# A change to a kernel

A Trainium2 kernel in raw Bass. Each change is traced through the code before it is run; then its result is given, and at the end why.

## The inputs

From the reference program:

~~~python
kernel_name = 'mk_xattn_ffn_d2_seqx_r4_875f87'
~~~

The reference program's inputs, by name, type and shape:

~~~text
x: float32 [8, 256, 256]
ctx_1024: float32 [8, 256, 256]
mask_BxSxS2_bf0: bool [8, 256, 256]
L0_xattn_Wq: float32 [256, 256]
L0_xattn_Wk: float32 [256, 256]
L0_xattn_Wv: float32 [256, 256]
L0_xattn_Wout: float32 [256, 256]
L0_xattn_b_out: float32 [256]
L0_ffn_Wg: float32 [256, 16]
L0_ffn_bg: float32 [16]
L0_ffn_bias: float32 [16]
L0_ffn_W1: float32 [16, 256, 512]
L0_ffn_b1: float32 [16, 512]
L0_ffn_W2: float32 [16, 512, 256]
L0_ffn_b2: float32 [16, 256]
L1_xattn_Wq: float32 [256, 256]
L1_xattn_bq: float32 [256]
L1_xattn_Wk: float32 [256, 256]
L1_xattn_bk: float32 [256]
L1_xattn_Wv: float32 [256, 256]
L1_xattn_bv: float32 [256]
L1_xattn_Wo: float32 [256, 256]
L1_xattn_bo: float32 [256]
L1_ffn_ln_g: float32 [256]
L1_ffn_ln_b: float32 [256]
L1_ffn_Wr: float32 [256, 7]
L1_ffn_W1: float32 [7, 256, 1024]
L1_ffn_W3: float32 [7, 256, 1024]
L1_ffn_W2: float32 [7, 1024, 256]
L1_ffn_W1s: float32 [256, 1024]
L1_ffn_W3s: float32 [256, 1024]
L1_ffn_W2s: float32 [1024, 256]
~~~

## The kernel

This version passes the check below. Parts that the changes do not touch are left out, as marked.

~~~python
from contextlib import ExitStack, contextmanager
import numpy as np
import concourse.bass as bass
from concourse import mybir
F32 = mybir.dt.float32
F32R = mybir.dt.float32r
BF16 = mybir.dt.bfloat16
I32 = mybir.dt.int32
U32 = mybir.dt.uint32
U8 = mybir.dt.uint8
ALU = mybir.AluOpType
ACT = mybir.ActivationFunctionType
AX = mybir.AxisListType
P = 128
B, S, D = 8, 256, 256
T = B * S
NT = T // P
TPB = S // P
DC = D // P
H = 16
# ... lines 21 to 68 left out
    m["before"] = sb("before", [P, P])
# ... lines 70 to 96 left out
def load_stack(eng, stack, j, parts_dram, w, n, loaded, only=range(PARTS)):
# ... lines 98 to 108 left out
def attend_block(nc, m, layer, W, parts_dram, vals, fill, ctxT, x=None, masks=None, ye=None, constants=False, ahead=None):
# ... lines 110 to 113 left out
    with ctx:
# ... lines 115 to 152 left out
        if ye is not None:
# ... lines 154 to 186 left out
        AHEAD = 2 * H
        FEED, NORM = 2, 3
# ... lines 189 to 212 left out
        def normed_ahead(n):
            return not isinstance(n, int) or n + NORM < B
        def batches(eng, batch):
            batch(0, 0, 0, True, False)
            with eng.Fori(0, (B - NORM - 1) // 2) as i:
                batch(2 * i + 1, 1, i, False, False)
                batch(2 * i + 2, 0, i + 1, False, False)
            for n in range(B - NORM, B):
# ... lines 221 to 235 left out
        def split(eng, f, w):
            j, at = f % 2, KINDS.index(w)
            whole, r, pt = full[:, j, at], rest[:, at], parts[:, j, at]
            eng.wait_ge(taken[w], f + 1)
            if f >= 2:
                eng.wait_ge(parts_stored[j], 16 * len(KINDS) * (f // 2))
            first = eng.tensor_copy(pt[:, 0], whole)
            eng.drain()
            eng.tensor_tensor(r, whole, pt[:, 0], ALU.subtract)
            eng.drain()
            second = eng.tensor_copy(pt[:, 1], r)
            eng.drain()
            third = eng.tensor_tensor(pt[:, 2], r, pt[:, 1], ALU.subtract)
            if f == 0 and w == 0:
                first.then_inc(piece_ready, 1)
                second.then_inc(piece_ready, 1)
            third.then_inc(parts_ready[w], 1)
# ... lines 253 to 258 left out
            eng.tensor_tensor(shut[:, :, f], shut[:, :, f], later[:], ALU.add).then_inc(shut_ready, 1)
        def rows_back(eng, f):
            for loaded in back_loaded:
                eng.wait_ge(loaded, 16 * TPB * (f + 1))
        def stats_at(f, ring, t):
            return NT + ring[0] * TPB + t if ring else f * TPB + t
        def root(eng, f, n):
            def of(ap, lo=f * TPB):
                return ap[:, lo:lo + n * TPB]
            y, nh, b, a, off = of(rstd), of(spread), of(bits), of(near), of(offset)
            at = stats_at(f, (f % 2,) if ye is not None and f >= NORM else None, 0)
            mean, var = of(mean_var[:, :, 0], at), of(mean_var[:, :, 1], at)
            eng.tensor_scalar(nh, var, LN_EPS, None, ALU.add)
            eng.drain()
            eng.tensor_copy(b, nh.bitcast(I32))
            eng.tensor_scalar(nh, nh, -0.5, None, ALU.mult)
            eng.drain()
            eng.tensor_scalar(y.bitcast(I32), b, -0.5, float(MAGIC), ALU.mult, ALU.add)
            for _ in range(3):
                eng.drain()
                eng.tensor_tensor(a, y, y, ALU.mult)
                eng.drain()
                eng.tensor_tensor(a, a, nh, ALU.mult)
                eng.drain()
                eng.tensor_scalar(a, a, 1.5, None, ALU.add)
                eng.drain()
                eng.tensor_tensor(y, y, a, ALU.mult)
            eng.drain()
            eng.tensor_tensor(a, mean, y, ALU.mult)
            eng.drain()
            return eng.tensor_scalar(off, a, -1.0, None, ALU.mult)
        @block.sync
        def _(sp):
            def load_context(f):
                if f >= 2:
                    sp.wait_ge(v_made, f - 1)
                sp.dma_start(cst[:, f % 2], ctxT.rearrange("(c p) t -> p c t", p=P)[:, :, f * S:(f + 1) * S]).then_inc(ctx_loaded[f % 2], 16)
            def load_x(part):
                tiles = (slice(0, TPB), slice(TPB, NORM * TPB), slice(NORM * TPB, NT))[part]
                sp.dma_start(m["xres"][:, tiles], x[:, tiles]).then_inc(x_loaded[part], 16)
            def load_matrix(dst, name, loaded):
                sp.dma_start(dst[:], W[name].rearrange("(c p) n -> p c n", p=P)).then_inc(loaded, 16)
            def load_flags(part):
                some = (slice(0, FEED * TPB * S), slice(FEED * TPB * S, B * TPB * S))[part]
                for w in range(2):
                    sp.dma_start(flags[:, w, some], masks[:, w, some]).then_inc(flags_loaded[part], 16)
            if x is not None:
                load_x(0)
                load_context(0)
                load_matrix(wk, "Wk", wk_loaded)
                load_matrix(wq, "Wq", wq_loaded)
                load_matrix(wv, "Wv", wv_loaded)
                load_x(1)
                if causal:
                    load_flags(0)
# ... lines 314 to 319 stand in the diff
            def store(f, i, w):
                sp.wait_ge(parts_ready[w], f + 1)
                store_parts(sp, parts_dram, w, f, parts[:, f % 2, i], parts_stored[f % 2])
            def store_and_load(f, i, w):
                store(f, i, w)
                sp.wait_ge(parts_stored[f], 16 * (i + 1))
                load_stack(sp, stacks[w], f, parts_dram, w, f, stacks_loaded[f])
            def first_queries():
                for part in range(PARTS):
                    sp.wait_ge(piece_ready if part < PARTS - 1 else parts_ready[0], part + 1 if part < PARTS - 1 else 1)
                    dst = parts_dram[0, 0, part].rearrange("c p s -> p c s")
                    sp.dma_start(dst, parts[:, 0, KINDS.index(0), part]).then_inc(pieces_stored[part], 16)
                for part in range(PARTS):
                    sp.wait_ge(pieces_stored[part], 16)
                    load_stack(sp, qs, 0, parts_dram, 0, 0, stacks_loaded[0], (part,))
                sp.sem_inc(parts_stored[0], 16)
            if ye is not None:
# ... lines 337 to 344 stand in the diff
            load_context(1 + FEED)
            if causal:
                load_flags(1)
            for f in range(FEED, B):
                j = f % 2
                for i, w in enumerate(KINDS):
                    store(f, i, w)
                sp.wait_ge(scoredT, (f + 1) * H)
                if f + FEED < B:
                    load_context(f + FEED)
                sp.wait_ge(parts_stored[j], 16 * len(KINDS) * (f // 2 + 1))
                for w in KINDS:
                    load_stack(sp, stacks[w], j, parts_dram, w, f, stacks_loaded[j])
        @block.gpsimd
        def _(pool):
            zero_parts = [buf.rearrange("r d -> (r d)").rearrange("(p f) -> p f", p=P) for buf in fill]
            def clear_rows(n):
# ... lines 362 to 369 stand in the diff
                            pool.wait_ge(back_loaded[c], 16 * (f * TPB + t))
                        pool.indirect_dma_start(back[:, f, t, c], None, ye, bass.IndirectOffsetOnAxis(ap=at, axis=0)).then_inc(back_loaded[c], 16)
            def arrived(f):
                rows_back(pool, f)
                pool.sem_inc(rows_here, 1)
            def values(n):
                pool.wait_ge(v_taken, n + 1)
                if n >= 2:
                    pool.wait_ge(valued, (n - 1) * NG + 2)
                for t in range(TPB):
                    to = v[:, n % 2, t, :, 0:DK]
                    if biased:
                        last = pool.tensor_tensor(to, vals[:, n * TPB + t], bvb[:].rearrange("p (h d) -> p h d", h=H), ALU.add)
                    else:
                        last = pool.tensor_copy(to, vals[:, n * TPB + t])
                last.then_inc(v_ready, 1)
            def join_bias(f):
                pool.wait_ge(h_ready, f + 1)
                xt = m["xres"][:, f * TPB:(f + 1) * TPB]
                pool.tensor_tensor(xt, xt, bo[:].unsqueeze(1).to_broadcast([P, TPB, D]), ALU.add).then_inc(bo_joined, 1)
            if ye is not None:
                for f in range(NORM):
                    gather(f)
            if constants:
                pool.memset(m["ident"][:], 0.0)
                pool.drain()
                pool.affine_select(out=m["ident"][:], in_=m["ident"][:], compare_op=ALU.not_equal, fill=1.0,
                                   base=0, pattern=[[-1, P]], channel_multiplier=1).then_inc(ident_ready, 1)
                pool.memset(m["minus"][:], 0.0)
                for part in range(2):
                    pool.drain()
                    last = pool.affine_select(out=m["minus"][:], in_=m["minus"][:], compare_op=ALU.not_equal, fill=-1.0,
                                              base=-(KS + part * G), pattern=[[-1, G], [0, S]], channel_multiplier=1)
                last.then_inc(minus_ready, 1)
                pool.tensor_copy(m["identb"][:], m["ident"][:]).then_inc(identb_ready, 1)
            if causal:
                pool.memset(later[:], 0.0)
                pool.drain()
                for t in range(TPB):
                    pool.affine_select(out=later[:, 0, t], in_=later[:, 0, t], compare_op=ALU.is_ge, fill=MASKED,
                                       base=t * P, pattern=[[-1, S]], channel_multiplier=1)
                    last = pool.affine_select(out=later[:, 1, t], in_=later[:, 1, t], compare_op=ALU.is_ge, fill=MASKED,
                                              base=-t * P, pattern=[[1, S]], channel_multiplier=-1)
                last.then_inc(later_ready, 1)
            if ye is None:
                pool.memset(v[:], 1.0)
            if constants:
                pool.memset(m["ones"][:], 1.0)
                pool.memset(m["before"][:], 1.0)
                pool.drain()
                pool.affine_select(out=m["before"][:], in_=m["before"][:], compare_op=ALU.is_gt, fill=0.0,
                                   base=0, pattern=[[1, P]], channel_multiplier=-1)
            pool.drain()
            if ye is not None:
                pool.wait_ge(ahead["loaded"], ahead["count"])
# ... lines 425 to 433 stand in the diff
            if ahead is None:
                pool.wait_ge(bo_loaded, 16)
# ... lines 436 to 452 stand in the diff
                if fed(n):
                    split(pool, f, 0)
                    if causal:
                        close(pool, f)
                clear_rows(n)
            if fill:
                pool.wait_ge(zeros_stored, 16 * len(fill) * B)
        @block.vector
        def _(dve):
            lead(dve, reduced, RING)
            lead(dve, normed, 2)
            lead(dve, out_taken, 1)
            def combine(f, t, c):
                xt = xres_tile(f, t)
                dve.scalar_tensor_tensor(out=xt, in0=back[:, bass.ds(f, 1), t, c, :].rearrange("p a d -> p (a d)"),
                                         scalar=m["gate"][:, c, bass.ds(f * TPB + t, 1)], in1=xt, op0=ALU.mult, op1=ALU.add)
            def moments(f, t, ring=None):
                dve.bn_stats(row_stats[:, stats_at(f, ring, t), :], xres_tile(f, t))
            def averages(f, ring=None):
                for t in range(TPB):
                    last = dve.bn_aggr(mean_var[:, stats_at(f, ring, t), :], row_stats[:, stats_at(f, ring, t), :])
                return last
            def reduce(at, u):
                qt, x0, heads = UNITS[u]
                dve.wait_ge(scored, ready(group(at) * NU + u))
                src = ps[:, unit_bank(at, u), :].rearrange("p (h k) -> p h k", h=heads)[:, :, 0:keys(qt)]
                dve.tensor_reduce(tops_at(at[3])[:, qt, x0:x0 + heads], src, AX.X, ALU.max).then_inc(reduced, 1)
            def tops(at):
                g = at[3]
                tp, pt = tops_at(g), top_parts[:, g % 2]
                floor = FLOOR if causal else -3e38
                dve.drain()
                dve.tensor_scalar(pt[:, :, 0], tp, floor, None, ALU.max)
                dve.drain()
                dve.scalar_tensor_tensor(out=pt[:, :, 1], in0=tp, scalar=floor, in1=pt[:, :, 0], op0=ALU.max, op1=ALU.subtract).then_inc(top_ready, 1)
            def normalize(at):
                n, j, r, g = at
                dve.wait_ge(o_turned, ready(group(at)))
                sums, dst = by_query(at)[:, :, :, DK], share[:, g % 2]
                if causal:
                    dve.tensor_scalar(dst, sums, 1e-30, None, ALU.max)
                    dve.drain()
                    dve.reciprocal(dst, dst)
                else:
                    dve.reciprocal(dst, sums)
                dve.drain()
                dve.tensor_tensor(on[:, j, :, g * G:(g + 1) * G, :], by_query(at)[:, :, :, 0:DK],
                                  dst.unsqueeze(3).to_broadcast([P, TPB, G, DK]), ALU.mult).then_inc(normed, 1)
            def residual(n):
                dve.wait_ge(bo_joined, n + 1)
                dve.wait_ge(out_made, n + 1)
                xt = m["xres"][:, bass.ds(n * TPB, TPB), :]
                dve.tensor_tensor(xt, xt, ps[:, XB, :].rearrange("p (t d) -> p t d", t=TPB), ALU.add).then_inc(out_taken, 1)
            def statistics(n, t):
# ... lines 507 to 517 left out
            def batch(n, j, r, first, last):
                f = n + NORM
                gathered = ye is not None and normed_ahead(n)
                for g in range(NG):
                    at = (n, j, r, g)
                    more, started = not (last and g == NG - 1), not (first and g == 0)
                    for u in range(NU):
                        if g == 0 and u == 0 and gathered:
                            dve.wait_ge(rows_here, f + 2 - NORM)
# ... lines 527 to 538 left out
                        if g in (0, 1) and first and ye is None:
                            if g == 0 and u == 0:
                                dve.wait_ge(x_loaded[2], 16)
                            for i in range(2 * (g * NU + u), min(2 * (g * NU + u + 1), (B - NORM) * TPB)):
                                moments(NORM + i // TPB, i % TPB)
# ... lines 544 to 552 left out
                    if g == 2 and first and ye is None:
                        set_keys(1)
                    if g == 1 and gathered:
                        dve.drain()
                        averages(f, (1 - j,)).then_inc(spread_ready, 1)
                    if g == 1 and first and ye is None:
                        dve.drain()
                        for i in range(NORM, B):
                            closing = averages(i)
                        closing.then_inc(spread_ready, 1)
                    if g == 3 and not first:
                        aggregate(n - 1)
            def prepare(f, n, k):
                for i in range(f, f + n):
                    if ye is not None:
                        rows_back(dve, i)
                        for c in range(2):
                            if c:
                                dve.drain()
                            for t in range(TPB):
                                combine(i, t, c)
                        dve.drain()
                    else:
                        dve.wait_ge(x_loaded[i > 0], 16)
                    for t in range(TPB):
                        moments(i, t)
                dve.drain()
                for i in range(f, f + n):
                    averages(i)
                dve.drain()
                some = slice(f * TPB, (f + n) * TPB)
                dve.tensor_scalar(spread[:, some], mean_var[:, some, 1], LN_EPS, None, ALU.add).then_inc(var_ready, 1)
                dve.wait_ge(root_made, k)
                dve.reciprocal(rstd[:, some], rstd[:, some])
                dve.drain()
                dve.scalar_tensor_tensor(out=offset[:, some], in0=mean_var[:, some, 0], scalar=-1.0, in1=rstd[:, some],
                                         op0=ALU.mult, op1=ALU.mult).then_inc(root_ready, 1)
            if ye is not None:
                dve.memset(v[:], 1.0).then_inc(v_cleared, 1)
                set_keys(0)
                set_keys(1)
                split(dve, 0, 1)
                prepare(0, 1, 1)
                split(dve, 1, 1)
                split(dve, 0, 0)
                prepare(1, 1, 2)
                prepare(NORM - 1, 1, 3)
            else:
                prepare(0, 1, 1)
                split(dve, 0, 1)
                prepare(1, NORM - 1, 2)
                split(dve, 0, 0)
                if constants:
                    dve.wait_ge(minus_ready, 1)
                set_keys(0)
                if causal:
# ... lines 609 to 618 stand in the diff
            dve.drain()
            for t in range(TPB):
                statistics(B - 1, t)
            aggregate(B - 1)
        @block.scalar
        def _(act):
            lead(act, exped, RING)
            def norm_rows(f, j, t):
                if t == 0:
                    if ye is not None:
                        act.wait_ge(root_ready, f + 1)
                    elif isinstance(f, int):
                        act.wait_ge(root_ready, (1, 2, 2, 3)[min(f, NORM)])
                    else:
                        act.wait_ge(root_ready, 3)
                    if not (isinstance(f, int) and f < 2):
                        act.wait_ge(h_turned, f - 1)
                i = bass.ds(f * TPB + t, 1)
                last = act.activation(h[:, j, t, :], xres_tile(f, t), ACT.Identity, scale=rstd[:, i], bias=offset[:, i])
                if t == TPB - 1:
                    last.then_inc(h_ready, 1)
            def take_turned(f, j):
                act.wait_ge(h_turned, f + 1)
                if not (isinstance(f, int) and f < 2):
                    act.wait_ge(made[0], f - 1)
                act.activation(hT[:, j].rearrange("p c s -> p (c s)"), ps[:, place(f, OB), :], ACT.Copy).then_inc(hT_ready, 1)
            def take_whole(f, j, w):
                bank, to = place(f, (TB, SB)[w]), full[:, j, KINDS.index(w)]
                act.wait_ge(made[w], f + 1)
                if not (isinstance(f, int) and f < 2):
                    act.wait_ge(parts_ready[w], f - 1)
                if biased:
                    for c in range(DC):
                        last = act.activation(to[:, c, :], ps[:, bank, c * S:(c + 1) * S], ACT.Identity, bias=bias[:, w, c:c + 1])
                else:
                    last = act.activation(to.rearrange("p c s -> p (c s)"), ps[:, bank, :], ACT.Copy)
                last.then_inc(taken[w], 1)
            def take_values(f):
                act.wait_ge(v_made, f + 1)
                act.activation(vals[:, bass.ds(f * TPB, TPB), :, :],
                               ps[:, place(f, OB), :].rearrange("p (t h d) -> p t h d", t=TPB, h=H), ACT.Copy).then_inc(v_taken, 1)
            def take(at):
                g = at[3]
                act.wait_ge(valued, ready(group(at), 2))
                act.wait_ge(normed, free(group(at)))
                act.activation(o[:, g % 2], ps[:, OB + g % 2, 0:S], ACT.Copy).then_inc(o_ready, 1)
            def take_all(n):
                act.wait_ge(all_turned, n + 1)
                act.activation(oT[:].rearrange("p c s -> p (c s)"), ps[:, XB, :], ACT.Copy).then_inc(all_taken, 1)
            def take_unit(n, j, slot):
                kind, f = TAKEN.get(slot), n + FEED
                if kind is None or not comes(n, kind):
                    return
                if kind == "k":
# ... lines 673 to 681 left out
            def batch(n, j, r, first, last):
                for g in range(NG):
# ... lines 684 to 690 left out
                    for x0 in range(G):
                        slot = g * G + x0
                        take_unit(n, j, slot)
                        act.wait_ge(scoredT, ready(n * H + slot, AHEAD))
# ... lines 695 to 701 left out
            if ye is not None:
# ... lines 703 to 708 left out
            for f in range(FEED):
                if ye is None:
# ... lines 711 to 715 left out
                if f == 0:
                    square_root(1, 1 if ye is not None else NORM - 1, 2)
                if ye is None:
                    take_values(f)
            if ye is not None:
                square_root(NORM - 1, 1, 3)
# ... lines 722 to 726 left out
        def _(pe):
            lead(pe, valued, 2)
            lead(pe, scoredT, AHEAD)
# ... lines 730 to 782 left out
            def scoreT(at, x0):
# ... lines 784 to 787 left out
                if x0 == 0 and g == 0:
                    pe.wait_ge(keys_set, 1 if ye is None and isinstance(n, int) and n == 0 else 2)
# ... lines 790 to 896 left out
            if ye is not None:
# ... lines 898 to 902 left out
            for f in range(FEED):
                if ye is None:
# ... lines 905 to 913 left out
                if ye is None:
# ... lines 915 to 923 left out
            if constants:
                pe.wait_ge(identb_ready, 1)
            for u in range(NU):
                score((0, 0, 0, 0), u)
            batches(pe, batch)
            ended = (B - 1, 1, None, NG - 1)
            value(ended)
            turn_o(ended)
            pe.wait_ge(out_taken, B)
            turn_all(B - 1, 1)
            for t in range(TPB):
                project(B - 1, t)
def route_block(nc, m, layer, E, a, hall, shared=None, biases=None, rows=None, W=None, ctxT=None, ahead=None):
    ctx = ExitStack()
    with ctx:
        def sb(name, shape, dt=F32):
            return ctx.enter_context(nc.sbuf_tensor(f"{name}_r{layer}", shape, dt))
        signal = ctx.enter_context(signals(nc, m["resting"]))
        def sem(name):
            return signal(f"{name}_r{layer}")
        def sems(name, n=2):
            return [sem(f"{name}{j}") for j in range(n)]
        capped = layer == 1
        N2 = 2 * NT
        wr = sb("wr", [P, DC, E])
        bias = sb("bias", [P, 2, E])
        lng = sb("lng", [P, 2, D])
        hn = sb("hn", [P, B, TPB, D]) if capped else None
        hT = sb("hT", [P, 2, DC, S])
        logits = sb("logits", [P, NT, E])
        left = sb("left", [P, NT, E])
        fall = sb("fall", [P, E])
        rise = sb("rise", [P, E])
        steps = sb("steps", [P, NT])
        upto = sb("upto", [P, E, E])
        blocks = sb("blocks", [P, NB0])
        best = sb("best", [P, 2, NT])
        key = sb("key", [P, NT, E])
        keymax = sb("keymax", [P, NT])
        pick = sb("pick", [P, 2, NT, E])
        upto_tile = sb("upto_tile", [P, 2, NT, E])
        work = sb("work", [P, N2, E])
        load = sb("load", [P, E])
        full = sb("full", [P, E, NT])
        nblk = sb("nblk", [P, E])
        cum = sb("cum", [P, E, E])
        last_blk = sb("last_blk", [P, E])
        base = sb("base", [P, E])
        past = sb("past", [P, NB0, E])
        owner = sb("owner", [P, NB0])
        pos = sb("pos", [P, N2])
        home = sb("home", [P, N2])
        kept = sb("kept", [P, N2])
        slotf = sb("slotf", [P, N2])
# ... lines 978 to 984 stand in the diff
        h_ready, turned, hT_ready = sem("h_ready"), sems("turned"), sems("hT_ready")
        rows_stored = sem("rows_stored")
        logits_made = sems("logits_made")
        gap_ready, gap_exp = sem("gap_ready"), sem("gap_exp")
        logits_taken, picked = sem("logits_taken"), sem("picked")
        totals_made, ranks_made = sem("totals_made"), sem("ranks_made")
        block = ctx.enter_context(nc.Block())
        loads = 16 * 3
        @block.sync
        def _(sp):
            sp.dma_start(wr[:], a["Wr" if capped else "Wg"].rearrange("(c p) e -> p c e", p=P)).then_inc(w_loaded, 16)
            for x, name in enumerate(("ln_g", "ln_b") if capped else ("bg", "bias")):
                dst = lng if capped else bias
                sp.dma_start(dst[:, x, :], a[name].partition_broadcast(P)).then_inc(w_loaded, 16)
            if biases:
                b1, b2, b_loaded = biases
                sp.dma_start(b1[:], a["b1"]).then_inc(b_loaded, 16)
                sp.dma_start(b2[:].rearrange("p e d -> p (e d)"), a["b2"].rearrange("e d -> (e d)").partition_broadcast(P)).then_inc(b_loaded, 16)
                for n in range(B):
                    sp.wait_ge(h_ready, n + 1)
                    sp.dma_start(rows[n * S:(n + 1) * S, :].rearrange("(t p) d -> p t d", p=P),
                                 hall[:, n * TPB:(n + 1) * TPB]).then_inc(rows_stored, 16)
                loaded = ahead["loaded"]
                for name in ("Wk", "Wv", "Wq", "Wo"):
                    sp.dma_start(ahead[name.lower()][:], W[name].rearrange("(c p) n -> p c n", p=P)).then_inc(loaded, 16)
                for w, name in enumerate(("bq", "bk")):
                    sp.dma_start(ahead["bias"][:, w], W[name].rearrange("(c p) -> p c", p=P), allow_slow_non_contiguous=True).then_inc(loaded, 16)
                for name in ("bo", "bv"):
                    sp.dma_start(ahead["bo" if name == "bo" else "bvb"][:], W[name].partition_broadcast(P)).then_inc(loaded, 16)
                for j in range(2):
                    sp.dma_start(ahead["cst"][:, j], ctxT.rearrange("(c p) t -> p c t", p=P)[:, :, j * S:(j + 1) * S]).then_inc(loaded, 16)
                sp.wait_ge(rows_stored, 16 * B)
            if shared:
                sw, sw_loaded = shared
                sp.dma_start(sw[:], a["W_1"][0].rearrange("f p n -> p f n")).then_inc(sw_loaded, 16)
        @block.gpsimd
        def _(pool):
            def small(out, pattern, base=0, channel=0):
                return pool.iota(out, pattern=pattern, base=base, channel_multiplier=channel,
                                 allow_small_or_imprecise_dtypes=True)
            small(fall[:], [[-1, E]], base=E)
            small(rise[:], [[1, E]])
            small(steps[:], [[P, NT]])
            small(blocks[:], [[1, NB0]])
            small(upto[:], [[-1, E], [1, E]])
            pool.drain()
            pool.tensor_scalar(upto[:], upto[:], 0.0, None, ALU.is_le).then_inc(const_ready, 1)
            if not capped:
                small(m["count"][:], [[1, P]])
                small(m["token"][:], [[P, NT]], channel=1)
        @block.scalar
        def _(act):
            rstd_steps_scalar(act, m, var_ready, root_ready)
            for n in range(B):
                i, j = n // 2, n % 2
                act.wait_ge(turned[j], i + 1)
                if i:
                    act.wait_ge(logits_made[j], i)
# ... lines 1043 to 1046 left out
        def _(pe):
# ... lines 1048 to 1057 left out
            ranks = ps[:, RB, 0:N2 * E].rearrange("p (c t e) -> p c t e", c=2, t=NT)
            def rank(q):
                pe.wait_ge(picked, q + 1)
                lo, hi = q * TQ, (q + 1) * TQ
                pe.matmul(ranks[:, :, lo:hi], m["before"][:], pick[:, :, lo:hi], start=q == 0, stop=False, skip_group_check=True)
                lo = max(lo, 1)
                pe.matmul(ranks[:, :, lo:hi], m["ones"][:], upto_tile[:, :, lo - 1:hi - 1], start=False, stop=True, skip_group_check=True)
            turn(0)
            for n in range(B):
                i, j = n // 2, n % 2
                if n + 1 < B:
                    turn(n + 1)
                pe.wait_ge(hT_ready[j], i + 1)
                q = n // BQ
                if q >= 2:
                    pe.wait_ge(logits_taken, q - 1)
                for t in range(TPB):
                    at = (n % BQ * TPB + t) * E
                    for c in range(DC):
                        last = pe.matmul(ps[:, LB + q % 2, at:at + E], hT[:, j, c, t * P:(t + 1) * P], wr[:, c, :], start=c == 0, stop=c == DC - 1)
                last.then_inc(logits_made[j], 1)
                if n % BQ == BQ - 1 and q:
                    rank(q - 1)
            pe.wait_ge(picked, QUARTERS)
            for c in range(2):
                last = pe.matmul(ps[:, CB, 0:E], m["ones"][:], upto_tile[:, c, NT - 1], start=c == 0, stop=c == 1)
            last.then_inc(totals_made, 1)
            rank(QUARTERS - 1)
            pe.matmul(ranks[:, 1], m["ones"][:], upto_tile[:, 0, NT - 1].unsqueeze(1).to_broadcast([P, NT, E]),
                      start=False, stop=True, skip_group_check=True).then_inc(ranks_made, 1)
        @block.vector
        def _(dve):
            rstd_steps_vector(dve, m, var_ready, root_ready)
            dve.wait_ge(w_loaded, loads)
            dve.wait_ge(const_ready, 1)
            if not capped:
                dve.tensor_tensor(bias[:, 0], bias[:, 0], bias[:, 1], ALU.add)
                dve.drain()
            def norm(n):
                for t in range(TPB):
                    k = n * TPB + t
                    last = dve.tensor_scalar(hn[:, n, t, :] if capped else hall[:, k], m["xres"][:, k], m["mv"][:, k:k + 1, 0], m["rstd"][:, k:k + 1],
                                             ALU.subtract, ALU.mult)
                if capped:
                    dve.drain()
                    dve.tensor_tensor(hn[:, n], hn[:, n], lng[:, 0].unsqueeze(1).to_broadcast([P, TPB, D]), ALU.mult)
                    dve.drain()
                    last = dve.tensor_tensor(hall[:, n * TPB:(n + 1) * TPB], hn[:, n], lng[:, 1].unsqueeze(1).to_broadcast([P, TPB, D]), ALU.add)
                last.then_inc(h_ready, 1)
            def then(ins):
                dve.drain()
            def pick_two(q):
                tiles = slice(q * TQ, (q + 1) * TQ)
                def over_tiles(ap):
                    return ap.unsqueeze(1).to_broadcast([P, TQ, E])
# ... lines 1113 to 1119 stand in the diff
                else:
                    dve.tensor_tensor(logits[:, tiles], made, over_tiles(bias[:, 0]), ALU.add).then_inc(logits_taken, 1)
                dve.drain()
                src = logits
                for c in range(2):
                    then(dve.tensor_reduce(best[:, c, tiles], src[:, tiles], AX.X, ALU.max))
                    then(dve.tensor_tensor(key[:, tiles], src[:, tiles], over_experts(best[:, c, tiles]), ALU.is_equal))
                    then(dve.tensor_tensor(key[:, tiles], key[:, tiles], over_tiles(fall[:]), ALU.mult))
                    then(dve.tensor_reduce(keymax[:, tiles], key[:, tiles], AX.X, ALU.max))
                    then(dve.tensor_tensor(pick[:, c, tiles], over_tiles(fall[:]), over_experts(keymax[:, tiles]), ALU.is_equal))
                    if c == 0:
                        then(dve.scalar_tensor_tensor(out=left[:, tiles], in0=pick[:, 0, tiles], scalar=MASKED, in1=logits[:, tiles],
                                                      op0=ALU.mult, op1=ALU.add))
                        src = left
                gap = dve.tensor_tensor(e2[:, tiles], best[:, 1, tiles], best[:, 0, tiles], ALU.subtract)
                if q == QUARTERS - 1:
                    gap.then_inc(gap_ready, 1)
                for t in range(q * TQ, (q + 1) * TQ):
                    if t:
                        last = dve.tensor_tensor(upto_tile[:, :, t], upto_tile[:, :, t - 1], pick[:, :, t], ALU.add)
                    else:
                        last = dve.tensor_copy(upto_tile[:, :, t], pick[:, :, t])
                    if t < (q + 1) * TQ - 1:
# ... lines 1143 to 1149 stand in the diff
                    for n in range((q + AHEAD) * BQ, (q + AHEAD + 1) * BQ):
                        norm(n)
                pick_two(q)
            def over_all(ap):
                return ap.unsqueeze(1).to_broadcast([P, N2, E])
            picks = pick[:].rearrange("p c t e -> p (c t) e")
            if capped:
                dve.tensor_tensor(work[:], over_all(rise[:]), picks, ALU.mult)
                dve.drain()
                then(dve.tensor_reduce(home[:], work[:], AX.X, ALU.add))
            else:
                dve.wait_ge(totals_made, 1)
                then(dve.tensor_copy(load[:], ps[:, CB, 0:E]))
                then(dve.tensor_tensor(full[:], load[:].unsqueeze(2).to_broadcast([P, E, NT]), steps[:].unsqueeze(1).to_broadcast([P, E, NT]), ALU.is_gt))
                then(dve.tensor_reduce(nblk[:], full[:], AX.X, ALU.add))
                then(dve.tensor_tensor(cum[:], nblk[:].unsqueeze(1).to_broadcast([P, E, E]), upto[:], ALU.mult))
                then(dve.tensor_reduce(last_blk[:], cum[:], AX.X, ALU.add))
                then(dve.tensor_tensor(base[:], last_blk[:], nblk[:], ALU.subtract))
                then(dve.tensor_scalar(base[:], base[:], float(P), None, ALU.mult))
            dve.wait_ge(gap_exp, 1)
            then(dve.tensor_scalar(m["gate"][:, 0], e2[:], 1.0, None, ALU.add))
            then(dve.reciprocal(m["gate"][:, 0], m["gate"][:, 0]))
            then(dve.tensor_tensor(m["gate"][:, 1], m["gate"][:, 0], e2[:], ALU.mult))
            dve.wait_ge(ranks_made, 1)
            ranks = ps[:, RB, 0:N2 * E].rearrange("p (n e) -> p n e", n=N2)
            if capped:
                then(dve.tensor_tensor(work[:], ranks, picks, ALU.mult))
                then(dve.tensor_reduce(pos[:], work[:], AX.X, ALU.add))
                then(dve.tensor_scalar(kept[:], pos[:], float(CAP), None, ALU.is_lt))
                then(dve.scalar_tensor_tensor(out=slotf[:], in0=home[:], scalar=float(CAP), in1=pos[:], op0=ALU.mult, op1=ALU.add))
                gates = m["gate"][:].rearrange("p c t -> p (c t)")
                then(dve.tensor_tensor(gates, gates, kept[:], ALU.mult))
                then(dve.tensor_tensor(home[:], slotf[:], kept[:], ALU.mult))
                dve.tensor_copy(m["slot_back"][:].rearrange("p c t -> p (c t)"), home[:])
                then(dve.tensor_scalar(kept[:], kept[:], -OUT_OF_RANGE, OUT_OF_RANGE, ALU.mult, ALU.add))
                then(dve.tensor_tensor(slotf[:], slotf[:], kept[:], ALU.add))
                dve.tensor_copy(m["slot"][:].rearrange("p c t -> p (c t)"), slotf[:])
            else:
                then(dve.tensor_tensor(work[:], ranks, over_all(base[:]), ALU.add))
                then(dve.tensor_tensor(work[:], work[:], picks, ALU.mult))
                then(dve.tensor_reduce(pos[:], work[:], AX.X, ALU.add))
                dve.tensor_copy(m["slot_back"][:].rearrange("p c t -> p (c t)"), pos[:])
                dve.tensor_copy(m["place"][:], pos[:])
                then(dve.tensor_tensor(past[:], last_blk[:].unsqueeze(1).to_broadcast([P, NB0, E]), blocks[:].unsqueeze(2).to_broadcast([P, NB0, E]), ALU.is_le))
                then(dve.tensor_reduce(owner[:], past[:], AX.X, ALU.add))
                then(dve.tensor_scalar(owner[:], owner[:], float(E - 1), None, ALU.min))
                dve.tensor_copy(m["block_expert"][:], owner[:])
def experts0_block(nc, m, a, rows, ye, b1, b2, b_loaded):
    ctx = ExitStack()
    with ctx:
        def sb(name, shape, dt=F32):
            return ctx.enter_context(nc.sbuf_tensor(f"{name}_e0", shape, dt))
        signal = ctx.enter_context(signals(nc, m["resting"]))
        def sem(name):
# ... lines 1204 to 1255 left out
        def _(act):
# ... lines 1257 to 1267 left out
            def store(i, j):
                n = RING * i + j
                act.wait_ge(y_ready, ready(n, 2))
                act.dma_start(ye[bass.ds(n * P, P), :], y[:, j]).then_inc(y_stored[j], 16)
# ... lines 1272 to 1375 left out
def experts1_block(nc, m, a, hall, xe, ye, out, sw, sw_loaded):
    ctx = ExitStack()
    with ctx:
# ... lines 1379 to 1416 left out
        class Lot:
            def __init__(self, v, tiles=None):
                self.v, self.tiles = v, tiles
                self.count = XT if tiles is None else len(tiles)
                self.first_row = [0, XT // 2 * P]
                self.rows = [self.count // 2 * P, (self.count // 2 * P) if tiles else CAP - XT // 2 * P]
                early = tiles and tiles in SHARED[:FIRST]
# ... lines 1424 to 1437 left out
        def weights(lot, c, q):
            return swp[:, c, q] if lot.tiles else wp[:, c % 2, q]
# ... lines 1440 to 1452 left out
        def _(sp):
# ... lines 1454 to 1456 left out
            for half in range(2):
                t, row = S2.tiles[0] + half * S2.count // 2, E1 * CAP + S2.first_row[half]
# ... lines 1459 to 1478 left out
            last = S3.tiles[0]
# ... lines 1480 to 1486 left out
        def _(pool):
# ... lines 1488 to 1495 left out
            with pool.Fori(0, E1) as e:
# ... lines 1497 to 1499 left out
                pool.dma_start(ye[bass.ds(e * CAP, full), :].rearrange("(n p) d -> p n d", p=P), y[:, 0:XT - 1]).then_inc(y_stored, 16)
                pool.dma_start(ye[bass.ds(e * CAP + full, LAST), :], y[0:LAST, XT - 1]).then_inc(y_stored, 16)
                pool.wait_ge(y_stored, 32 * (e + 1))
                pool.sem_inc(y_free, 1)
            for t in range(NT):
                for c in range(2):
                    if t:
                        pool.wait_ge(back_loaded[(t - 1) // 2][c], 16 * ((t - 1) % 2 + 1))
                    pool.indirect_dma_start(back[:, t, c], None, ye,
                                            bass.IndirectOffsetOnAxis(ap=m["slot_back"][:, c, t:t + 1], axis=0)).then_inc(back_loaded[t // 2][c], 16)
        @block.scalar
        def _(act):
# ... lines 1512 to 1530 left out
            def body(lot, row, following, previous):
                v = lot.v
                for u in range(UN):
# ... lines 1534 to 1540 left out
                    if u == 0 and previous and not previous.tiles:
# ... lines 1542 to 1548 left out
                    elif u % 2 == 0 and not lot.tiles:
# ... lines 1550 to 1553 left out
                if lot.tiles:
# ... lines 1555 to 1560 left out
        def _(dve):
# ... lines 1562 to 1571 left out
            def stage(lot, r):
                dve.wait_ge(x_turned, ready(lot.round0 + r, 1))
                at = lot.first_row[r] if lot.tiles else r * 2 * P
# ... lines 1575 to 1580 left out
            def shared_joins(lot, lo, hi):
                xt = m["xres"][:, lot.tiles[lo]:lot.tiles[lo] + hi - lo].rearrange("p n d -> p (n d)")
                return dve.tensor_tensor(xt, xt, ps[:, YB + lo // 2:YB + hi // 2].rearrange("p b f -> p (b f)"), ALU.add)
            def routed_join(tiles):
                for c in range(2):
                    for t in tiles:
# ... lines 1587 to 1590 left out
            def finish(lot):
                v = lot.v
                if lot.tiles:
# ... lines 1594 to 1609 left out
            def body(lot, row, following, previous):
                v = lot.v
                for u in range(UN):
# ... lines 1613 to 1627 left out
                    elif u % 2 == 0 and not lot.tiles:
# ... lines 1629 to 1634 left out
                    else:
                        if u % 2:
# ... lines 1637 to 1639 left out
                            if u < lot.tiles[0]:
# ... lines 1641 to 1649 left out
        def _(pe):
# ... lines 1651 to 1653 left out
            def turn(lot, r):
                if lot in (S0, S1, S3):
                    src = hall[:, lot.tiles[0]:lot.tiles[0] + lot.count]
# ... lines 1657 to 1665 left out
            def first(lot, u):
# ... lines 1667 to 1670 left out
                elif half == 0 and not lot.tiles:
# ... lines 1672 to 1710 left out
def two_layers(nc, a, out):
    with ExitStack() as ctx:
# ... lines 1713 to 1721 left out
        with ExitStack() as layer, signals(nc, m["resting"]) as signal:
# ... lines 1723 to 1734 left out
            with nc.sbuf_tensor("vals_1", [P, NT, H, DK], F32) as vals:
                attend_block(nc, m, 1, W[1], parts[1], vals, (), a["ctxT"], ye=ye0, ahead=ahead)
# ... lines 1737 to 1776 left out
~~~

## The check

Each version is built for the chip and then run in the instruction-level simulator with its race detector on. The run must end, and the outputs must be finite and agree with the reference within bounds. A version can fail by a data race, a semaphore race, a deadlock, NaN or inf, wrong values, a read of memory that it has not written, or a refusal by the build. The simulator fills memory that was never written with NaN and refuses most reads of bytes that still belong to an earlier tile. The race detector takes semaphore waits and drains, with what follows from them, as order. Queue order serves between TensorE's matmuls and transposes, except in the row-tile case below; on another engine it does not order a compute instruction's write after an earlier compute instruction's read, whatever the distance. It also counts as data races, when nothing orders them, two engines on one PSUM bank and 32-partition quadrant, reads included; two matmuls from different row tiles of one tiling mode into one bank and quadrant; and two Pool instructions in which different Q7 cores both read or both write the same 16 partitions, the cores being counted from each operand's start partition. A wait on an engine's compute instruction covers its earlier compute instructions. Most reads of SBUF or PSUM bytes last written under another tensor's name are refused, padding included.

## Change 1, to the kernel above

~~~diff
--- before.py
+++ after.py
@@ -314,6 +314,7 @@
                 load_context(1)
                 sp.dma_start(bo[:], W["bo"].partition_broadcast(P)).then_inc(bo_loaded, 16)
                 load_matrix(wo, "Wo", wo_loaded)
+                load_x(2)
             else:
                 for loaded in ctx_loaded:
                     lead(sp, loaded, 16)
@@ -337,8 +338,6 @@
                 rows_back(sp, 0)
             store_and_load(0, 0, 1)
             first_queries()
-            if ye is None:
-                load_x(2)
             load_context(FEED)
             store_and_load(1, 0, 1)
             store_and_load(1, 1, 0)
@@ -362,8 +361,8 @@
                 for part in zero_parts:
                     cols = part.shape[1] // B
                     pool.dma_start(part[:, n * cols:(n + 1) * cols], zeros[:, 0:cols]).then_inc(zeros_stored, 16)
-            def gather(f):
-                for t in range(TPB):
+            def gather(f, tiles=range(TPB)):
+                for t in tiles:
                     for c in range(2):
                         at = m["slot_back"][:, c, f * TPB + t:f * TPB + t + 1]
                         if f:
@@ -425,9 +424,7 @@
                 pool.wait_ge(v_cleared, 1)
             values(0)
             if ye is not None:
-                for f in range(NORM, B):
-                    gather(f)
-                    arrived(f - 1)
+                gather(NORM)
             if causal:
                 pool.wait_ge(shut_ready, 1)
                 close(pool, 1)
@@ -436,17 +433,26 @@
             join_bias(0)
             join_bias(1)
             if ye is not None:
-                arrived(B - 1)
+                split(pool, 1, 0)
+                for f in range(NORM - 1, NORM + 1):
+                    arrived(f)
             if fill:
                 pool.memset(zeros[:], 0.0)
                 pool.drain()
             for n in range(B):
                 f = n + FEED
+                coming = n + NORM + 1
+                if ye is not None and coming < B:
+                    gather(coming, (0,))
                 if n + 1 < B:
                     values(n + 1)
+                if ye is not None and coming < B:
+                    gather(coming, (1,))
                 if fed(n):
                     split(pool, f, 1)
                     join_bias(f)
+                if ye is not None and coming < B:
+                    arrived(coming)
                 if ye is not None and normed_ahead(n) or n == 0:
                     pool.wait_ge(spread_ready, n + 1)
                     root(pool, n + NORM, 1 if ye is not None else B - NORM).then_inc(root_ready, 1)
@@ -609,10 +615,11 @@
                     dve.wait_ge(later_ready, 1)
                     close(dve, 0)
                 split(dve, 1, 1)
-            split(dve, 1, 0)
             for u in range(NU):
                 reduce((0, 0, 0, 0), u)
             tops((0, 0, 0, 0))
+            if ye is None:
+                split(dve, 1, 0)
             batches(dve, batch)
             normalize((B - 1, 1, None, NG - 1))
             residual(B - 1)
@@ -978,7 +985,7 @@
         e2 = sb("e2", [P, NT])
         ps = ctx.enter_context(nc.psum_tensor(f"route_ps_{layer}", [P, 8, 512], F32))
         TB, LB, RB, CB = 0, 2, 4, 5
-        QUARTERS = 4
+        QUARTERS = 1 if capped else 4
         BQ, TQ = B // QUARTERS, NT // QUARTERS
         w_loaded, const_ready = sem("w_loaded"), sem("const_ready")
         var_ready, root_ready = sem("var_ready"), sem("root_ready")
@@ -1113,7 +1120,7 @@
                 def over_experts(ap):
                     return ap.unsqueeze(2).to_broadcast([P, TQ, E])
                 for j in range(2):
-                    dve.wait_ge(logits_made[j], q + 1)
+                    dve.wait_ge(logits_made[j], (q + 1) * BQ // 2)
                 made = ps[:, LB + q % 2, 0:TQ * E].rearrange("p (t e) -> p t e", t=TQ)
                 if capped:
                     dve.tensor_copy(logits[:, tiles], made).then_inc(logits_taken, 1)
@@ -1143,7 +1150,7 @@
                         dve.drain()
                 last.then_inc(picked, 1)
             AHEAD = 2
-            for n in range(AHEAD * BQ):
+            for n in range(min(B, AHEAD * BQ)):
                 norm(n)
             for q in range(QUARTERS):
                 if q + AHEAD < QUARTERS:
~~~

### Trace

1. Hunks in order.
- SP, first layer: `load_x(2)` joins the `x is not None` branch after `wo`. It touches `m["xres"]` tiles 6..15 and `x_loaded[2]`.
- SP: the old `load_x(2)` after `first_queries()` goes.
- Pool: `gather(f, tiles=range(TPB))`, which touches `back`, `back_loaded[c]`.
- Pool: the loop over f = 3..7 becomes `gather(NORM)`.
- Pool: `arrived(B - 1)` becomes `split(pool, 1, 0)` plus `arrived(2)`, `arrived(3)`. In the batch loop, `gather(coming, (0,))`, `gather(coming, (1,))` and `arrived(coming)` appear with `coming = n + 4`.
- DVE: `split(dve, 1, 0)` goes for layer 1, and moves behind `tops((0,0,0,0))` for layer 0. It touches `rest`, `parts[:, 1]`, `parts_ready[0]`.
- Route: `QUARTERS = 1 if capped else 4`, the wait `(q + 1) * BQ // 2`, and `range(min(B, AHEAD * BQ))`.

2. `load_x(2)`. The DMA writes xres tiles 6..15 and nothing earlier in layer 0 is printed as writing them. DVE reads them behind `dve.wait_ge(x_loaded[2], 16)`. The issue is earlier and has no wait in front of it, so no SP wait can hold it. Tiles 0..1 and 2..5 have their own semaphores, `x_loaded[0]` and `[1]`. Each counts a single DMA, so its 16 is that DMA's full count.

3. Gather counts. Each gather with f > 0 waits `back_loaded[c] >= 16 * (f * TPB + t)`. For f = 3 these are 96 and 112. For coming = 4 at n = 0 they are 128 and 144; for coming = 7 at n = 3 they are 224 and 240. Each call therefore waits for its predecessor on the same semaphore. The Trainium skill warns that two DMAs in flight on one semaphore can fill each other's count. Only f = 0, t = 0 and 1 overlap that way, and they are waited on together at 32. Splitting a gather round `values(n + 1)` keeps the sequence t = 0, t = 1. `arrived(coming)` waits 16 * 2 * (coming + 1), e.g. 160 for 4, after both tiles are issued.

4. `rows_here`. Does DVE get the right row set? `dve.wait_ge(rows_here, f + 2 - NORM)` is n + 2. Increments: `arrived(2)` gives 1, `arrived(3)` gives 2, `arrived(4)` at n = 0 gives 3, and `arrived(7)` at n = 3 gives 6. Batch 0 needs 2 for rows 3, batch 2 needs 4 for rows 5, batch 4 needs 6 for rows 7. The counts match. `coming < B` ends at n = 3, and DVE's last gathered batch is n = 4.

5. Can the later arrivals lock up? Batch n of DVE needs Pool trip n - 1 to pass `values(n)`, `split(pool, n + 1, 1)`, `join_bias(n + 1)` and `arrived(n + 3)`. These wait for `v_taken`, `valued` of batches up to n - 2, `taken[1] >= n + 2`, `parts_stored` of f = n - 1, `back_loaded` and `h_ready >= n + 2`. ACT provides the latter from its work on f = n + 1, in batch n - 1. None needs DVE's batch n. `arrived` stands before `pool.wait_ge(spread_ready, n)`, so that wait cannot withhold it. The exact slots in `TAKEN` are left out. For batch 0, Pool must pass `join_bias(1)` (`h_ready >= 2`, from `prepare(1, 1, 2)` and ACT) and `split(pool, 1, 0)` (`taken[0] >= 2`, ACT's opening loop). Both precede DVE's batch 0.

6. `split(pool, 1, 0)` in layer 1 writes the scratch `rest[:, at]`, which DVE's `split(dve, 0, 0)` also wrote and read. Its own wait, `taken[0] >= 2`, comes from ACT's `take_whole(1, 1, 0)`, which for f < 2 waits only on `made[0]`. That names no DVE work directly. The neighbours on Pool settle it: `join_bias(1)` directly before waits `h_ready >= 2`. That increment is ACT's `norm_rows(1)`, behind `act.wait_ge(root_ready, f + 1)`, i.e. 2. The second `root_ready` increment is the last instruction of `prepare(1, 1, 2)`, which DVE runs after `split(dve, 0, 0)`. A wait on an engine's compute instruction covers its earlier compute instructions, so DVE's read of `rest` is finished.

7. The same chain settles the semaphore. `parts_ready[0]` gets its first increment from DVE and its second from Pool. SP's wait for 1 in `first_queries` could only be met wrongly if Pool could come first, and step 6 excludes that. SP's `store(1, 1, 0)` waits 2. ACT's `take_whole(3)` also waits 2 before overwriting `full[:, 1]`. `piece_ready` is raised only at f == 0.

8. Pool against itself. `split(pool, 2, 0)` rewrites `rest[:, at]` after split 1's `third` read it. Queue order does not serve for a write after a read, but split issues `eng.drain()` between `first` and the write of r. Operands are SBUF tensors, all starting at the same partition, so each Q7 core keeps its 16 partitions; Pool already runs this routine for f >= 2. `rest` of kind 1 passes from DVE's `split(1, 1)` to `split(pool, 2, 1)`, and in layer 1 `prepare(1, 1, 2)` follows that split too.

9. DVE without the split in layer 1. The removed `taken[0] >= 2` wait guarded only `full[:, 1]`; the following `reduce` has its own `scored` wait for PSUM. The drains that vanish stood between `prepare(2, 1, 3)` and `reduce`, which does not read prepare's outputs. `tops` drains before reading the maxima.

10. Layer 0, `split(dve, 1, 0)` after the reduces. Does `scored` need its result? Scores of batch 0 use the f = 0 stacks, loaded by `store_and_load(0, 0, 1)` and `first_queries()`, both ahead of SP's wait for `parts_ready[0] >= 2`. `load_context(FEED)` is ahead as well. No cycle. Pool's `split(pool, 2, 0)` comes after `spread_ready >= 1`, raised in DVE's batch 0 at g == 1, after the moved split. `rest` and the `parts_ready[0]` order hold.

11. Route with QUARTERS = 1: BQ = 8, TQ = 16. PE makes n = 0..7 all in bank LB, columns (2n + t) * E, top 16 * E. The rank bank holds 32 * E in 512 words, so this fits. Each group's `start` clears bits but leaves finished data. `logits_made[j]` reaches 4 each, and the wait is 8 // 2 = 4. For layer 0, (q + 1) * 2 // 2 = q + 1 as before. `norm` covers 0..7, where an unclipped 16 would have run past B.

12. Rank. `n % BQ == BQ - 1 and q` is false at q = 0. PE waits `picked >= 1`, makes totals in CB, then `rank(0)`: `start` is true, tiles 0..15, then tiles 1..15 from `upto_tile` 0..14. The final matmul adds column 1's base. `gap_ready` fires at q = 0 with all of `e2` written. `logits_taken` has no wait in this form. Lines 1048-1057 are left out.

13. Weighing. Counts, scratch buffers and lock-up paths all close. The riskiest new access is Pool's write of `rest` in `split(pool, 1, 0)`, closed by `pool.wait_ge(h_ready, f + 1)` in `join_bias(1)` through `root_ready >= 2`. Residual doubt lies in unseen slot tables. The forecast is that the version passes.

Verdict before the run: it passes the check (chance of passing: 88 in 100).

### Result

The version passed the check. It also gave the right result on a Trainium2 chip.

## Why change 1 passed

A near version failed with a data race:

~~~text
PsumBankConflict: PSUM bank conflict (core 0): DVE READ(route_ps_1) and the earlier PE WRITE(route_ps_1) both use PSUM bank 2, partitions 0-31, and nothing orders them: the earlier instruction is PE instruction #3497 and engine DVE is only synchronized with PE instructions through #3473.
Prior Instruction I-9059 :  PE Matmult out=[dt.float32@route_ps_1_set+1087:[[4096, 128], [1, 7]]] in=[dt.float32@wr_r1_set+7:[[14, 128], [1, 7]], dt.float32@hT_r1_set+384:[[1024, 128], [1, 128]]] start_tensor_calc=False stop_tensor_calc=True tile_size=(128, 128) tile_position=(0, 0)  update:S[logits_made0_r1]++1
[cut]
~~~

From that version to this one:

~~~diff
--- before.py
+++ after.py
@@ -1121,5 +1121,5 @@
                     return ap.unsqueeze(2).to_broadcast([P, TQ, E])
                 for j in range(2):
-                    dve.wait_ge(logits_made[j], q + 1)
+                    dve.wait_ge(logits_made[j], (q + 1) * BQ // 2)
                 made = ps[:, LB + q % 2, 0:TQ * E].rearrange("p (t e) -> p t e", t=TQ)
                 if capped:
~~~

Route layer 1 is the easiest place to break. With `QUARTERS = 1 if capped else 4`, `BQ` is 8, so all eight batches write one logits bank. DVE's `pick_two(0)` then reads all 16 tiles of it at once. `dve.wait_ge(logits_made[j], (q + 1) * BQ // 2)` asks for 4 on each semaphore, and each gets four increments (n = 0, 2, 4, 6 and n = 1, 3, 5, 7). PE has therefore left the bank. For layer 0, `BQ` is 2 and the wait stays q + 1.

The near version kept `q + 1`, so DVE waited for 1 on each and was covered only through n = 1. Its message fits: PSUM bank 2 is `LB`, and offset 1087 less 1024 is 63, or 9 * 7, so n = 4, t = 1. The update on `logits_made0_r1` is that semaphore's third increment. The DVE read is likely the `dve.tensor_copy(logits[:, tiles], made)`.

The deciding rule is the check's, and the message states it: two engines on one bank and quadrant need an order. The PSUM page makes the same pair a hardware collision. The near version on a chip: not run.

The trace in hindsight. The forecast was right. Step 11 decided it: it recounts `logits_made[j]` to 4 against 8 // 2 = 4. It does not spell out that the old `q + 1` would let DVE into a bank PE still writes, which is what the near version showed. Steps 3 and 4 recount correctly: 96 and 112, 128 and 144, 224 and 240, and six `rows_here` increments for batch 4's need of 6. Step 5 leaned on the left-out `TAKEN` slots and step 12 noted left-out PE lines. The pass settles both for the simulator, and the correct chip result is separate evidence that this version ran without a hang there.

To carry over. When a change merges several rounds of a PSUM producer into one, recount each consumer's waits: together they must cover the merged round's last write to the bank and quadrant read, unless the producer itself waits for the consumer before that write, since a count per round now covers only the first few writes.
